# A change to a kernel

A Trainium2 kernel in Tile for eight cores. Each change is traced through the code before it is run; then its result is given, and at the end why.

## The inputs

From the reference program:

~~~python
kernel_name = 'mk_adaln_d2_jaxref_r4_b434e5'
~~~

The reference program's inputs, by name, type and shape, before any split over the cores:

~~~text
L0_attn_hidden_states: bfloat16 [4, 1024, 256]
L0_attn_Wq: bfloat16 [256, 256]
L0_attn_Wk_down: bfloat16 [64, 256]
L0_attn_Wv_down: bfloat16 [64, 256]
L0_attn_q_to_latent: bfloat16 [16, 16, 64]
L0_attn_v_up: bfloat16 [16, 64, 16]
L0_attn_Wout: bfloat16 [256, 256]
L0_ffn_Wr: bfloat16 [256, 16]
L0_ffn_br: bfloat16 [16]
L0_ffn_W1: bfloat16 [16, 256, 256]
L0_ffn_b1: bfloat16 [16, 256]
L0_ffn_g1: bfloat16 [16, 256]
L0_ffn_be1: bfloat16 [16, 256]
L0_ffn_W2: bfloat16 [16, 256, 256]
L0_ffn_b2: bfloat16 [16, 256]
L0_c: bfloat16 [4, 256]
L0_wmod: bfloat16 [256, 1536]
L1_attn_w_qkv: bfloat16 [768, 256]
L1_attn_w_proj: bfloat16 [256, 256]
L1_attn_b_proj: bfloat16 [256]
L1_attn_w_dwc: bfloat16 [256, 3]
L1_attn_b_dwc: bfloat16 [256]
L1_ffn_router_w: bfloat16 [256, 8]
L1_ffn_router_b: bfloat16 [8]
L1_ffn_expert_w: bfloat16 [8, 256, 256]
L1_ffn_expert_b: bfloat16 [8, 256]
L1_c: bfloat16 [4, 256]
L1_wmod: bfloat16 [256, 1536]
~~~

## The kernel

This version passes the check below. Parts that the changes do not touch are left out, as marked.

~~~python
import contextlib
import numpy as np
import ml_dtypes
import concourse.bass as bass
from concourse import mybir
from concourse.kernels.custom_comms.mesh import tile_mesh_allgather_device
BF = mybir.dt.bfloat16
F32 = mybir.dt.float32
I32 = mybir.dt.int32
ACTF = mybir.ActivationFunctionType
ALU = mybir.AluOpType
AX = mybir.AxisListType
GROUPS = [list(range(8))]
def input_shard_spec():
    pair = ("core_a", "core_b")
    return {
        "L0_attn_hidden_states": (pair, None, None),
        "L0_c": (pair, None),
        "L1_c": (pair, None),
    }
AFTER = (
    "t3 b0 t3 b0 t3 b0 t3 b0 b0 b0 b0 t3 b0 t3 b0 a1 a1 b0 b0 b0 b0 a1 b0 b0 a1 c1 b0 a1 flag a1 c1 b0 a1 c1 if b0 a1 "
    "b1 k0 b1 b1 b1 b1 b1 k0 b1 b1 b1 b1 k0 b1 b1 k0 b1 b1 k0 b1 k0 b1 b1").split()
def _const_tables():
    p = np.arange(128)
    i = np.arange(64)
    tab = np.zeros((2, 64, 192), np.float32)
    for c in range(2):
        tab[c, p[1:64], p[1:64]] = 1.0
        tab[c, 0, 64:128] = 1.0 - c
        tab[c, :, 128:192] = -1e30 * (i[None, :] < i[:, None])
        tab[c, 0, 128:192] = -1e30
    tab = np.concatenate([tab, tab], axis=1)
    com = np.zeros((128, 456), np.float32)
    com[:, 0:128] = np.eye(128)
    com[:, 128:256] = p[:, None] < p[None, :]
    com[:, 256:264] = p[:, None] // 16 == np.arange(8)[None, :]
    com[:, 264:328] = np.arange(1, 65)[None, :]
    com[:, 328:456] = 1.0
    den = np.zeros((128, 4, 128), np.float32)
    bcs = np.zeros((128, 4, 128), np.float32)
    for q in range(4):
        for hq in range(4):
            den[32 * hq + 16, q, 32 * hq + 8 * q:32 * hq + 8 * q + 8] = 1.0
            bcs[32 * hq + 8 * q, q, 32 * hq:32 * hq + 32] = 1.0
    com = np.concatenate([com, den.reshape(128, -1), bcs.reshape(128, -1)], axis=1)
    return tab.astype(ml_dtypes.bfloat16), com.astype(ml_dtypes.bfloat16)
def kernel(tc, ins, outs):
    nc = tc.nc
    out = outs[0]
    V, A, G, PE, SY = nc.vector, nc.scalar, nc.gpsimd, nc.tensor, nc.sync
    tab_np, com_np = _const_tables()
    tab_d = nc.inline_tensor(tab_np, name="parity_table")
    com_d = nc.inline_tensor(com_np, name="common_table")
    def after(inst, *firsts):
        for f in firsts:
            tc.add_manual_dep(inst.ins, f.ins.name, mybir.DependencyInfo(mybir.DependencyClass.NoSync, mybir.DependencyReason.DATA),
                              reason="keep the activation tables apart")
    with contextlib.ExitStack() as es:
        W = es.enter_context(tc.tile_pool(name="w", bufs=1))
        S = es.enter_context(tc.tile_pool(name="s", bufs=3))
        PS = es.enter_context(tc.tile_pool(name="ps", bufs=2, space=bass.MemoryType.PSUM))
        def pbig():
            return PS.tile([128, 2, 512], F32, name="pbig", tag="big", bufs=2)
        def pmid(name="pmid"):
            return PS.tile([128, 512], F32, name=name, tag="mid", bufs=2)
        def pacc(name="pacc"):
            return PS.tile([128, 512], F32, name=name, tag="acc", bufs=2)
        def bfv(ps):
            return ps.bitcast(BF)
        cT = W.tile([128, 2, 2], BF, name="cT")
        wmod = W.tile([128, 2, 2, 1536], BF, name="wmod")
        def load_c(eng, ly):
            eng.dma_start(out=cT[:, ly, :], in_=ins["L%d_c" % ly][0, :].rearrange("(c p) -> p c", p=128))
        def load_wmod(eng, ly, lo, hi):
            eng.dma_start(out=wmod[:, ly, :, lo:hi], in_=ins["L%d_wmod" % ly][:, lo:hi].rearrange("(c p) m -> p c m", p=128))
        pid = SY.partition_id()
        par = SY.snap(pid % 2)
        load_c(A, 0)
        com = W.tile([128, 1480], BF, name="com")
        A.dma_start(out=com[:, 0:456], in_=com_d[:, 0:456])
        load_wmod(A, 0, 0, 512)
        ident = com[:, 0:128]
        upper = com[:, 128:256]
        hmask = com[:, 256:264]
        iota1 = com[:, 264:328]
        ones = com[:, 328:456]
        densel = com[:, 456:968].rearrange("p (q x) -> p q x", q=4)
        bcsel = com[:, 968:1480].rearrange("p (q x) -> p q x", q=4)
        hid = ins["L0_attn_hidden_states"][0].rearrange("(j t c p) e -> c t p j e", t=2, c=2, p=64)
        xo = W.tile([128, 4, 256], BF, name="xo")
        xt = W.tile([128, 4, 256], BF, name="xt")
        for dst, pr in ((xo, par), (xt, 1 - par)):
            for t in range(2):
                SY.dma_start(out=dst[64 * t:64 * t + 64], in_=hid[bass.ds(pr, 1)][0, t])
        mask = W.tile([128, 192], BF, name="mask")
        SY.dma_start(out=mask[:], in_=tab_d[bass.ds(par, 1)][0])
        wk_nat = W.tile([128, 256], BF, name="wk_nat")
        A.dma_start(out=wk_nat[0:64, :], in_=ins["L0_attn_Wk_down"][:, :])
        A.dma_start(out=wk_nat[64:128, :], in_=ins["L0_attn_Wk_down"][:, :])
        wq_nat = W.tile([128, 2, 256], BF, name="wq_nat")
        A.dma_start(out=wq_nat[:], in_=ins["L0_attn_Wq"][:, :].rearrange("(c p) e -> p c e", p=128))
        q2l = W.tile([128, 2, 64], BF, name="q2l")
        A.dma_start(out=q2l[:], in_=ins["L0_attn_q_to_latent"][:, :, :].rearrange("(c h) d l -> (h d) c l", c=2))
        wv_nat = W.tile([64, 256], BF, name="wv_nat")
        SY.dma_start(out=wv_nat[:], in_=ins["L0_attn_Wv_down"][:, :])
        vup = W.tile([64, 16, 16], BF, name="vup")
        SY.dma_start(out=vup[:], in_=ins["L0_attn_v_up"][:, :, :].rearrange("h l d -> l h d"))
        SY.dma_start(out=com[:, 456:1480], in_=com_d[:, 456:1480])
        load_wmod(SY, 0, 512, 1536)
        wout_nat = W.tile([128, 2, 256], BF, name="wout_nat")
        SY.dma_start(out=wout_nat[:], in_=ins["L0_attn_Wout"][:, :].rearrange("(c p) e -> p c e", p=128))
        wr = W.tile([128, 2, 16], BF, name="wr")
        SY.dma_start(out=wr[:], in_=ins["L0_ffn_Wr"][:, :].rearrange("(c p) e -> p c e", p=128))
        brow = W.tile([128, 16], BF, name="brow")
        G.memset(brow[:], 0.0)
        SY.dma_start(out=brow[0:1, :], in_=ins["L0_ffn_br"][:].unsqueeze(0))
        b12 = W.tile([128, 3, 256], BF, name="b12")
        G.memset(b12[:], 0.0)
        SY.dma_start(out=b12[0:16, 0, :], in_=ins["L0_ffn_b1"][:, :])
        SY.dma_start(out=b12[0:16, 1, :], in_=ins["L0_ffn_b2"][:, :])
        SY.dma_start(out=b12[0:16, 2, :], in_=ins["L0_ffn_be1"][:, :])
        w1 = W.tile([128, 2, 16, 256], BF, name="w1")
        w2 = W.tile([128, 2, 16, 256], BF, name="w2")
        for wt, nm in ((w1, "L0_ffn_W1"), (w2, "L0_ffn_W2")):
            for e4 in range(4):
                es_ = slice(4 * e4, 4 * e4 + 4)
                for c in range(2):
                    SY.dma_start(out=wt[:, c, es_], in_=ins[nm][es_, 128 * c:128 * c + 128, :].rearrange("e p h -> p e h"))
        G1 = W.tile([128, 8, 256], BF, name="G1")
        for ei in range(2):
            SY.dma_start(out=G1[64 * ei:64 * ei + 64], in_=ins["L0_ffn_g1"][ei:16:2, :].unsqueeze(0).to_broadcast([64, 8, 256]))
        load_c(SY, 1)
        load_wmod(SY, 1, 0, 1536)
        wqkv_nat = W.tile([128, 6, 256], BF, name="wqkv_nat")
        SY.dma_start(out=wqkv_nat[:], in_=ins["L1_attn_w_qkv"][:, :].rearrange("(c p) e -> p c e", p=128))
        wp_nat = W.tile([128, 2, 256], BF, name="wp_nat")
        SY.dma_start(out=wp_nat[:], in_=ins["L1_attn_w_proj"][:, :].rearrange("(c p) e -> p c e", p=128))
        bprow = W.tile([1, 256], BF, name="bprow")
        SY.dma_start(out=bprow[:], in_=ins["L1_attn_b_proj"][:].unsqueeze(0))
        wdw = W.tile([128, 2, 3], BF, name="wdw")
        SY.dma_start(out=wdw[:], in_=ins["L1_attn_w_dwc"][:, :].rearrange("(c p) k -> p c k", p=128))
        bdw = W.tile([128, 2], BF, name="bdw")
        SY.dma_start(out=bdw[:], in_=ins["L1_attn_b_dwc"][:].rearrange("(c p) -> p c", p=128))
        rw = W.tile([128, 2, 8], BF, name="rw")
        SY.dma_start(out=rw[:], in_=ins["L1_ffn_router_w"][:, :].rearrange("(c p) e -> p c e", p=128))
        rbrow = W.tile([1, 8], BF, name="rbrow")
        SY.dma_start(out=rbrow[:], in_=ins["L1_ffn_router_b"][:].unsqueeze(0))
        we = W.tile([128, 2, 8, 256], BF, name="we")
        for c in range(2):
            SY.dma_start(out=we[:, c], in_=ins["L1_ffn_expert_w"][:, 128 * c:128 * c + 128, :].rearrange("e p h -> p e h"))
        eb = W.tile([8, 256], BF, name="eb")
        SY.dma_start(out=eb[:], in_=ins["L1_ffn_expert_b"][:, :])
        vid = V.partition_id()
        vpar = V.snap(vid % 2)
        vpeer = V.snap((vid // 2) * 2 + (1 - vpar))
        mhalf = W.tile([128, 16], F32, name="mhalf")
        G.memset(mhalf[:], -0.5)
        sel16 = W.tile([128, 16, 64], BF, name="sel16")
        iotaE = W.tile([128, 64, 16], BF, name="iotaE")
        last_pow = [None]
        def layernorm(xs, n, tag):
            st = S.tile([128, n, 6], F32, name="st" + tag, tag="st%d" % n)
            mv = S.tile([128, n, 2], F32, name="mv" + tag, tag="mv%d" % n)
            rs = S.tile([128, n], F32, name="rs" + tag, tag="rs%d" % n)
            for i, x in enumerate(xs):
                V.bn_stats(out=st[:, i, :], in_=x)
                V.bn_aggr(out=mv[:, i, :], in_=st[:, i, :])
            V.tensor_scalar(out=rs[:], in0=mv[:, :, 1], scalar1=1e-5, scalar2=None, op0=ALU.add)
            last_pow[0] = G.tensor_tensor(out=rs[:], in0=rs[:], in1=mhalf[:, 0:n], op=ALU.pow)
            return mv, rs
        def norm_apply(dst, x, mv, rs, i):
            V.tensor_scalar(out=dst, in0=x, scalar1=mv[:, i, 0:1], scalar2=rs[:, i:i + 1], op0=ALU.subtract, op1=ALU.mult)
        mods = W.tile([128, 2, 6, 2], F32, name="mods")
        sc = W.tile([128, 2, 2], BF, name="sc")
        gmod = W.tile([128, 2, 2, 2], F32, name="gmod")
        gbc = W.tile([128, 2, 256], F32, name="gbc")
        def silu_c(ly):
            th = S.tile([128, 2], F32, name="th")
            A.activation(out=th[:], in_=cT[:, ly, :], func=ACTF.Tanh, scale=0.5)
            V.tensor_scalar(out=th[:], in0=th[:], scalar1=1.0, scalar2=0.5, op0=ALU.add, op1=ALU.mult)
            V.tensor_tensor(out=sc[:, ly, :], in0=th[:], in1=cT[:, ly, :], op=ALU.mult)
        def mod_cols(ly, ks):
            pm = pmid("modp")
            for k in ks:
                for cc in range(2):
                    col = 2 * k + cc
                    for kc in range(2):
                        PE.matmul(pm[:, col:col + 1], lhsT=wmod[:, ly, kc, col * 128:(col + 1) * 128],
                                  rhs=sc[:, ly, kc:kc + 1], start=(kc == 0), stop=(kc == 1))
            k0 = ks[0]
            V.tensor_copy(out=mods[:, ly, k0:k0 + len(ks), :].rearrange("p a b -> p (a b)"), in_=pm[:, 2 * k0:2 * (k0 + len(ks))])
            for k in ks:
                if k in (1, 4):
                    V.tensor_scalar(out=mods[:, ly, k, :], in0=mods[:, ly, k, :], scalar1=1.0, scalar2=None, op0=ALU.add)
        def gate_vec(ly):
            src = mods[:, ly, 2:6:3, :]
            sg = S.tile([128, 2, 2], F32, name="sg")
            ab = S.tile([128, 2, 2], F32, name="ab")
            V.tensor_scalar(out=sg[:], in0=src, scalar1=0.0, scalar2=2.0, op0=ALU.is_ge, op1=ALU.mult)
            V.scalar_tensor_tensor(out=ab[:], in0=sg[:], scalar=-1.0, in1=src, op0=ALU.add, op1=ALU.mult)
            V.tensor_scalar(out=ab[:], in0=ab[:], scalar1=0.25, scalar2=None, op0=ALU.max)
            V.scalar_tensor_tensor(out=gmod[:, ly], in0=sg[:], scalar=-1.0, in1=ab[:], op0=ALU.add, op1=ALU.mult)
        def gate_rows(ly):
            hi = S.tile([128, 2], BF, name="ghi")
            lo = S.tile([128, 2], F32, name="glo")
            V.tensor_copy(out=hi[:], in_=gmod[:, ly, 1, :])
            V.tensor_tensor(out=lo[:], in0=gmod[:, ly, 1, :], in1=hi[:], op=ALU.subtract)
            dg = S.tile([128, 2, 2, 128], BF, name="dg", bufs=1)
# ... lines 210 to 221 left out
        AT_cm = tc.tile_pool(name="at", bufs=1)
        AT = AT_cm.__enter__()
        hT = AT.tile([128, 2, 8, 2, 64], BF, name="hT")
        def ln0(j):
# ... lines 226 to 228 left out
            for o, src in enumerate((xo, xt)):
                xn = S.tile([128, 256], BF, name="xn0", bufs=4)
# ... lines 231 to 238 left out
        bd = AT.tile([128, 2, 8, 64], BF, name="bd", tag="bdwos")
# ... lines 240 to 242 left out
        wkT = AT.tile([128, 2, 128], BF, name="wkT")
# ... lines 244 to 246 left out
        V.tensor_scalar(out=wkT[:], in0=bfv(pk)[:, 0:256].rearrange("p (a b) -> p a b", a=2), scalar1=0.125,
                        scalar2=None, op0=ALU.mult)
        wql = AT.tile([128, 2, 1024], BF, name="wql", tag="wqlpw")
# ... lines 250 to 258 left out
        wv = AT.tile([128, 2, 256], BF, name="wv")
# ... lines 260 to 266 left out
        kT = AT.tile([128, 8, 128], BF, name="kT")
        qT = AT.tile([128, 8, 512], BF, name="qT")
        vv = AT.tile([128, 8, 16, 32], BF, name="vv")
        G.memset(vv[:, :, :, 16:32], 0.0)
        G.memset(vv[:, :, :, 16:17], 1.0)
        def make_k(half):
            pk2 = pmid("pk2")
            for cc in range(2):
                PE.matmul(pk2[:], lhsT=wkT[:, cc, :], rhs=hT[:, cc, 4 * half:4 * half + 4].rearrange("p a b c -> p (a b c)"),
                          start=(cc == 0), stop=(cc == 1))
            V.tensor_copy(out=kT[:, 4 * half:4 * half + 4, :].rearrange("p a b -> p (a b)"), in_=pk2[:])
        def make_q(hp, eng):
            pq = pmid("pq")
            for cc in range(2):
                PE.matmul(pq[:].rearrange("p (a b) -> p a b", a=8), lhsT=wql[:, cc, hp * 128:(hp + 1) * 128],
                          rhs=hT[:, cc, :, 0, :], start=(cc == 0), stop=(cc == 1))
            if eng is A:
                A.copy(out=qT[:, hp, :], in_=pq[:])
            else:
                V.tensor_copy(out=qT[:, hp, :], in_=pq[:])
        def make_v(k, eng):
            pvv = pmid("pvv")
            for kk in range(2):
                for cc in range(2):
                    PE.matmul(pvv[:, kk * 256:(kk + 1) * 256], lhsT=hT[:, cc, k + kk].rearrange("p a b -> p (a b)"),
                              rhs=wv[:, cc, :], start=(cc == 0), stop=(cc == 1))
            o_ = vv[:, k:k + 2, :, 0:16]
            i_ = pvv[:].rearrange("p (k a b) -> p k a b", k=2, a=16)
            if eng is A:
                A.copy(out=o_, in_=i_)
            else:
                V.tensor_copy(out=o_, in_=i_)
        woT = AT.tile([128, 4, 256], BF, name="woT")
        wrs = W.tile([128, 2, 16], BF, name="wrs")
        rbias = W.tile([128, 16], F32, name="rbias")
        def small_weights():
            mod_cols(0, (2, 3, 4, 5))
            gate_vec(0)
            wos = AT.tile([128, 2, 512], BF, name="wos", tag="bdwos")
# ... lines 306 to 314 left out
            sbb = W.tile([128, 2, 128], BF, name="sbb")
# ... lines 316 to 331 left out
        x1 = W.tile([128, 4, 256], F32, name="x1")
        recs = AT.tile([128, 4, 128], BF, name="recs")
        g3 = W.tile([128, 10], F32, name="g3")
# ... lines 335 to 337 left out
        def spawn(gen, delay=0, prio=1, name=None):
            clock[1] += 1
            tasks.append([clock[0] + delay, prio, clock[1], gen, name])
        def advance(name, n=1):
            for t in [t for t in tasks if t[4] == name]:
                for _ in range(n):
                    try:
                        next(t[3])
                    except StopIteration:
                        tasks.remove(t)
                        return
# ... lines 349 to 378 left out
        def tile_tail(j, av):
            osb = S.tile([128, 4, 128], BF, name="osb", bufs=2)
# ... lines 381 to 384 left out
                PE.matmul(dnm[:, 0:128], lhsT=densel[:, q, :], rhs=osb[:, q, :], start=(q == 0), stop=(q == 3))
            rec = recs[:, j, :]
            with nc.allow_low_precision("bf16 reciprocal feeds a bf16 product"):
                V.reciprocal(out=rec, in_=dnm[:, 0:128])
            yield 2
            prb = pmid("prb").rearrange("p (q x) -> p q x", q=4)
            for q in range(4):
                PE.matmul(prb[:, q, :], lhsT=bcsel[:, q, :], rhs=rec, start=True, stop=True)
            hdT = S.tile([128, 4, 128], BF, name="hdT", bufs=2)
            V.tensor_tensor(out=hdT[:], in0=osb[:], in1=prb, op=ALU.mult)
            yield 1
            py = pmid("py")
            for q in range(4):
                PE.matmul(py[:, 0:256], lhsT=hdT[:, q, :], rhs=woT[:, q, :], start=(q == 0), stop=(q == 3))
            V.tensor_tensor(out=x1[:, j, :], in0=py[:, 0:256], in1=xo[:, j, :], op=ALU.add)
            bits = rec.bitcast(mybir.dt.int16)
            g, t = j // 2, j % 2
            if t == 0:
                xn2s[g] = AT.tile([128, 2, 256], BF, name="xn2", bufs=2)
                lgs[g] = S.tile([128, 2, 16], F32, name="lg", bufs=2)
            xn2, lg = xn2s[g], lgs[g]
            mv, rs = layernorm([x1[:, j, :]], 1, "b")
            norm_apply(xn2[:, t, :], x1[:, j, :], mv, rs, 0)
            yield 3
            ptx = pmid("ptx")
            for cc in range(2):
                PE.transpose(bfv(ptx)[:, cc * 128:(cc + 1) * 128], xn2[:, t, cc * 128:(cc + 1) * 128], ident)
            h2T = S.tile([128, 2, 128], BF, name="h2T")
            V.tensor_copy(out=h2T[:].rearrange("p a b -> p (a b)"), in_=bfv(ptx)[:, 0:256])
            yield 1
            plg = pmid("plg")
            for cc in range(2):
                PE.matmul(plg[:, 0:16], lhsT=h2T[:, cc, :], rhs=wrs[:, cc, :], start=(cc == 0), stop=(cc == 1))
            V.tensor_tensor(out=lg[:, t, :], in0=plg[:, 0:16], in1=rbias[:], op=ALU.add)
            V.tensor_reduce(out=g3[:, j:j + 1], in_=bits, axis=AX.X, op=ALU.max)
            V.tensor_reduce(out=g3[:, 4 + j:5 + j], in_=bits, axis=AX.X, op=ALU.min)
            if j == 1:
                spawn(ffn_a(0), 0, 1, "a0")
            yield 1
        units = []
        for j in range(4):
            nb = 2 * j + 2
            for q in range(4):
                items = []
                for hp in range(2):
                    blocks = list(range(nb)) if hp == 0 else [nb - 2, nb - 1] + list(range(nb - 2))
                    for k in blocks:
                        items.append((hp, k, 64 if k == nb - 1 else 128))
                chunks, cur, used = [], [], 0
                for it in items:
                    if used + it[2] > 512:
                        chunks.append(cur)
                        cur, used = [], 0
                    cur.append(it)
                    used += it[2]
                chunks.append(cur)
                units.append((j, q, chunks))
        last_exp, late = [None], [None]
        def attention():
            acc = {}
            for j, q, chunks in units:
                nb = 2 * j + 2
                if q == 0:
                    acc[j] = pacc("av").rearrange("p (q x) -> p q x", q=4)
                pos, place = 0, {}
                for ci, ch in enumerate(chunks):
                    if ci == 0:
                        while 4 * j + q >= 3 and 4 * j + q - 3 not in av_done:
                            clock[0] += 1
                            run_due(2)
                    yield (j, q, ci)
                    if ci == 0:
                        pt_ = AT.tile([128, 2, 2 * 960 + 64], BF, name="pt", bufs=3)
                    st = pbig()
                    n = 0
                    for hp, k, w_ in ch:
                        for hh in range(2):
                            PE.matmul(st[:, hh, n:n + w_], lhsT=kT[64 * hh:64 * hh + 64, k, :],
                                      rhs=qT[64 * hh:64 * hh + 64, 2 * q + hp, 128 * j + 128 - w_:128 * j + 128],
                                      start=True, stop=(k < nb - 2))
                        if k >= nb - 2:
                            for hh in range(2):
                                PE.matmul(st[:, hh, n:n + 64], lhsT=mask[64 * hh:64 * hh + 64, 0:128],
                                          rhs=mask[64 * hh:64 * hh + 64, 128:192], start=False, stop=True)
                        place[(hp, k)] = pos + n
                        n += w_
                    last_exp[0] = A.activation(out=pt_[:, :, pos:pos + n], in_=st[:, :, 0:n], func=ACTF.Exp)
                    pos += n
                spawn(unit_av(j, q, pt_, place, acc[j]), 2, 0, "u")
        F = AT
        x2 = W.tile([128, 4, 256], F32, name="x2")
        pmv = W.tile([128, 2, 2, 16], BF, name="pmv")
        fouts, touts, yas = {}, {}, {}
        def ffn_a(g):
            xn2, lg = xn2s[g], lgs[g]
            m8 = S.tile([128, 2, 8], F32, name="m8", bufs=2)
            for t in range(2):
                V.max(out=m8[:, t, :], in_=lg[:, t, :])
            sel = S.tile([128, 2, 16], BF, name="sel", bufs=2)
            V.tensor_tensor(out=sel[:], in0=lg[:], in1=m8[:, :, 1:2].to_broadcast([128, 2, 16]), op=ALU.is_ge)
            yield 2
            pcs = pmid("pcs")
            PE.matmul(pcs[:, 0:16], lhsT=upper, rhs=sel[:, 0, :], start=True, stop=True)
            PE.matmul(pcs[:, 16:32], lhsT=ones, rhs=sel[:, 0, :], start=True, stop=False)
            PE.matmul(pcs[:, 16:32], lhsT=upper, rhs=sel[:, 1, :], start=False, stop=True)
            dd = S.tile([128, 2], F32, name="dd", bufs=2)
            V.tensor_tensor(out=dd[:], in0=m8[:, :, 0], in1=m8[:, :, 1], op=ALU.subtract)
            tau = S.tile([128, 2], F32, name="tau", bufs=2)
            A.activation(out=tau[:], in_=dd[:], func=ACTF.Tanh, scale=0.5)
            V.scalar_tensor_tensor(out=pmv[:, g], in0=pcs[:, 0:32].rearrange("p (t e) -> p t e", t=2), scalar=1.0, in1=sel[:],
                                   op0=ALU.add, op1=ALU.mult)
            Pm = F.tile([128, 2, 64, 16], BF, name="Pm", bufs=1)
            Pw = F.tile([128, 2, 64, 16], BF, name="Pw", tag="wqlpw", bufs=1)
            for t in range(2):
                V.tensor_tensor(out=Pm[:, t], in0=iotaE[:], in1=pmv[:, g, t:t + 1, :].to_broadcast([128, 64, 16]), op=ALU.is_equal)
            yield 3
            w2g = S.tile([128, 2], F32, name="w2g", bufs=2)
            V.tensor_scalar(out=w2g[:], in0=tau[:], scalar1=-0.5, scalar2=0.5, op0=ALU.mult, op1=ALU.add)
            eq1 = S.tile([128, 2, 16], F32, name="eq1", bufs=2)
            V.tensor_tensor(out=eq1[:], in0=lg[:], in1=m8[:, :, 0:1].to_broadcast([128, 2, 16]), op=ALU.is_ge)
            V.tensor_tensor(out=eq1[:], in0=eq1[:], in1=tau[:].unsqueeze(2).to_broadcast([128, 2, 16]), op=ALU.mult)
            wgt = S.tile([128, 2, 16], BF, name="wgt", bufs=2)
            wgf = S.tile([128, 2, 16], F32, name="wgf", bufs=2)
            V.tensor_tensor(out=wgf[:], in0=sel[:], in1=w2g[:].unsqueeze(2).to_broadcast([128, 2, 16]), op=ALU.mult)
            V.tensor_tensor(out=wgt[:], in0=wgf[:], in1=eq1[:], op=ALU.add)
            wgT0 = F.tile([16, 256], BF, name="wgT0", bufs=2)
            xg = F.tile([128, 2, 16, 64], BF, name="xg", bufs=1)
            z = F.tile([128, 8, 256], BF, name="z", bufs=2)
            dr = F.tile([128, 8, 128], BF, name="dr", bufs=2)
            PT = F.tile([128, 8, 2, 128], BF, name="PT", bufs=2)
            fouts[g] = (z, PT, dr, wgT0, xg)
            touts[g] = (PT, wgT0, wgt, Pw)
            if g == 0:
                spawn(ffn_t(0), 2, 1, "c0")
            for half in range(2):
                for cc in range(2):
                    pg = pmid("pg")
                    for t in range(2):
                        PE.matmul(pg[:], lhsT=xn2[:, t, cc * 128:(cc + 1) * 128],
                                  rhs=Pm[:, t, :, 8 * half:8 * half + 8].rearrange("p s e -> p e s"), start=(t == 0), stop=(t == 1))
                    src = pg[:].rearrange("p (a b) -> p a b", a=8)
                    if cc == 0 or g == 0:
                        V.tensor_scalar(out=xg[:, cc, 8 * half:8 * half + 8, :], in0=src, scalar1=mods[:, 0, 4, cc:cc + 1],
                                        scalar2=mods[:, 0, 3, cc:cc + 1], op0=ALU.mult, op1=ALU.add)
                    else:
                        A.activation(out=xg[:, cc, 8 * half:8 * half + 8, :], in_=src, func=ACTF.Identity,
                                     scale=mods[:, 0, 4, cc:cc + 1], bias=mods[:, 0, 3, cc:cc + 1])
                for t in range(2):
                    if t == half:
                        V.tensor_tensor(out=Pw[:, t], in0=Pm[:, t], in1=wgt[:, t:t + 1, :].to_broadcast([128, 64, 16]), op=ALU.mult)
                yield 1
            V.tensor_reduce(out=g3[:, 8 + g:9 + g], in_=pmv[:, g].rearrange("p a b -> p (a b)"), axis=AX.X, op=ALU.max)
            for p2 in range(4):
                ph = pmid("ph")
                for q in range(2):
                    PE.matmul(ph[:, q * 256:(q + 1) * 256], lhsT=sel16[:, 4 * p2 + 2 * q:4 * p2 + 2 * q + 2, :].rearrange("p a b -> p (a b)"),
                              rhs=b12[:, 0, :], start=(q == 0), stop=False, skip_group_check=True)
                    for cc in range(2):
                        for ei in range(2):
                            e = 4 * p2 + 2 * q + ei
                            o_ = ph[64 * ei:64 * ei + 64, q * 256:(q + 1) * 256]
                            PE.matmul(o_, lhsT=xg[:, cc, e, :], rhs=w1[:, cc, e, :], start=False, stop=(cc == 1),
                                      tile_position=(0, 64 * ei), skip_group_check=True)
                mv, rs = layernorm([ph[:, 0:256], ph[:, 256:512]], 2, "c")
                for q in range(2):
                    zi = V.scalar_tensor_tensor(out=z[:, 2 * p2 + q, :], in0=ph[:, q * 256:(q + 1) * 256], scalar=mv[:, q, 0:1],
                                           in1=G1[:, 2 * p2 + q, :], op0=ALU.subtract, op1=ALU.mult)
                    G.tensor_tensor(out=dr[:, 2 * p2 + q, :], in0=ident, in1=rs[:, q:q + 1].to_broadcast([128, 128]), op=ALU.mult)
                if g == 1:
                    late[0] = zi
                yield 1
            yield 1
        def ffn_t(g):
            PT, wgT0, wgt, Pw = touts[g]
            pgt = (pacc if g else pmid)("pgt")
            for t in range(2):
                PE.transpose(bfv(pgt)[0:16, 128 * t:128 * t + 128], wgt[:, t, :], ident)
            A.copy(out=wgT0[:], in_=bfv(pgt)[0:16, 0:256])
            yield 1
            for hf in range(2):
                ptp = (pacc if g else pmid)("ptp")
                for pr in range(4):
                    for t in range(2):
                        o_ = (pr * 2 + t) * 128
                        for ei in range(2):
                            PE.transpose(bfv(ptp)[64 * ei:64 * ei + 64, o_:o_ + 128], Pw[:, t, :, 8 * hf + 2 * pr + ei], ident,
                                         tile_position=(0, 64 * ei))
                if g == 1:
                    A.copy(out=PT[:, 4 * hf:4 * hf + 4].rearrange("p a b c -> p (a b c)"), in_=bfv(ptp)[:, 0:1024])
                else:
                    V.tensor_copy(out=PT[:, 4 * hf:4 * hf + 4].rearrange("p a b c -> p (a b c)"), in_=bfv(ptp)[:, 0:1024])
                yield 1
        def ffn_b(g):
            z, PT, dr, wgT0, _ = fouts[g]
            yb_ = []
            pzs, as_, yes = {}, {}, {}
            def first(p2):
                pzs[p2] = pbig()
                pz = pzs[p2][:, 0, :]
                pzv = pz.rearrange("p (q c x) -> p q c x", q=2, c=2)
                for q in range(2):
                    p_ = 2 * p2 + q
                    for cc in range(2):
                        PE.matmul(pzv[:, q, cc, :], lhsT=b12[:, 2, cc * 128:(cc + 1) * 128],
                                  rhs=sel16[:, 2 * p_:2 * p_ + 2, :].rearrange("p a b -> p (a b)"), start=True, stop=False)
                        PE.matmul(pzv[:, q, cc, :], lhsT=z[:, p_, cc * 128:(cc + 1) * 128], rhs=dr[:, p_, :], start=False, stop=True)
                as_[p2] = S.tile([128, 2, 2, 2, 64], BF, name="a")
                gl = A.activation(out=as_[p2][:].rearrange("p q c e x -> p (q c e x)"), in_=pz, func=ACTF.Gelu)
                after(gl, last_exp[0])
            def second(p2, q):
                pzz = pzs[p2]
                for cc in range(2):
                    for ei in range(2):
                        PE.matmul(pzz[64 * ei:64 * ei + 64, 1, q * 256:(q + 1) * 256], lhsT=as_[p2][:, q, cc, ei, :],
                                  rhs=w2[:, cc, 4 * p2 + 2 * q + ei, :], start=(cc == 0), stop=(cc == 1),
                                  tile_position=(0, 64 * ei), skip_group_check=True)
                if q == 0:
                    return
                yes[p2] = S.tile([128, 2, 256], BF, name="ye")
                A.copy(out=yes[p2][:].rearrange("p a b -> p (a b)"), in_=pzz[:, 1, :])
            def third(p2):
                if p2 == 0:
                    yb_.append(pacc("ya"))
                    yas[g] = yb_[0]
                ya = yb_[0]
                if p2 == 0:
                    for t in range(2):
                        PE.matmul(ya[:, t * 256:(t + 1) * 256], lhsT=wgT0[:, 128 * t:128 * t + 128], rhs=b12[0:16, 1, :],
                                  start=(t == 0), stop=False, skip_group_check=True)
                for q in range(2):
                    for t in range(2):
                        PE.matmul(ya[:, t * 256:(t + 1) * 256], lhsT=PT[:, 2 * p2 + q, t, :], rhs=yes[p2][:, q, :],
                                  start=False, stop=(p2 == 3 and q == 1), skip_group_check=True)
            for f, *p2 in ((first, 0), (first, 1), (second, 0, 0), (second, 0, 1), (second, 1, 0), (second, 1, 1), (third, 0),
                           (first, 2), (third, 1), (first, 3), (second, 2, 0), (second, 2, 1), (second, 3, 0), (second, 3, 1),
                           (third, 2), (third, 3)):
                f(*p2)
                yield 1
            ya = yb_[0]
            for t in range(2):
                tmp = S.tile([128, 256], F32, name="ytmp", bufs=2)
                o_ = V.tensor_tensor(out=tmp[:], in0=ya[:, 256 * t:256 * t + 256], in1=gbc[:, 0, :], op=ALU.mult)
                if late[0] is not None:
                    after(o_, late[0])
                V.tensor_tensor(out=x2[:, 2 * g + t, :], in0=tmp[:], in1=x1[:, 2 * g + t, :], op=ALU.add)
            yield 1
        fli = W.tile([1, 1], I32, name="fli")
        def guard_flag():
            bad = W.tile([128, 10], BF, name="bad")
            V.tensor_scalar(out=bad[:, 0:4], in0=g3[:, 0:4], scalar1=16256.0 + 80 * 128, scalar2=None, op0=ALU.is_gt)
            V.tensor_scalar(out=bad[:, 4:8], in0=g3[:, 4:8], scalar1=16256.0 - 80 * 128, scalar2=None, op0=ALU.is_lt)
            V.tensor_scalar(out=bad[:, 8:10], in0=g3[:, 8:10], scalar1=64.5, scalar2=None, op0=ALU.is_gt)
            pfl = pmid("pfl")
            PE.matmul(pfl[0:1, 0:10], lhsT=ones[:, 0:1], rhs=bad[:], start=True, stop=True)
            fl = W.tile([1, 1], F32, name="fl")
            V.tensor_reduce(out=fl[:], in_=pfl[0:1, 0:10], axis=AX.X, op=ALU.add)
            V.tensor_copy(out=fli[:], in_=fl[:])
        def guard_if():
            flv = nc.values_load(fli[0:1, 0:1], min_val=0, max_val=1280)
            with tc.If(flv > 0):
                guarded_layer0()
        def guarded_layer0():
            cut = AT.tile([128, 2, 2 * 960 + 64], BF, name="gcut", tag="pt", bufs=3)
            cutv = cut[:].rearrange("p a b -> p (a b)")[:, 0:1792]
            G.memset(cutv[:, 0:1024], 0.0)
            G.memset(cutv[:, 1024:1792], -1e30)
            G.memset(cutv[0:64, 896:1024], -1e30)
            pdg = pmid("gdg")
            for t in range(2):
                PE.matmul(pdg[64 * t:64 * t + 64, 0:128], lhsT=mask[0:64, 128:192], rhs=mask[0:64, 0:128], start=True, stop=True,
                          tile_position=(0, 64 * t))
                V.tensor_copy(out=cutv[64 * t:64 * t + 64, 768 + 128 * t:896 + 128 * t], in_=pdg[64 * t:64 * t + 64, 0:128])
            wk = AT.tile([128, 2, 2 * 960 + 64], BF, name="gwk", tag="pt", bufs=3)
            wk2 = AT.tile([128, 2, 2 * 960 + 64], BF, name="gwk2", tag="pt", bufs=3)
            sm = wk[:].bitcast(F32).rearrange("p a b -> p (a b)")[:, 0:1024]
            pr, prT = wk2[:, 0, 0:1024], wk2[:, 1, 0:1024]
            acc = F.tile([128, 4, 256], F32, name="gacc", tag="PT", bufs=2)
            h2f = F.tile([128, 2, 512], BF, name="h2f", tag="Pm", bufs=1)
            zb = F.tile([128, 8, 128], BF, name="gzb", tag="dr", bufs=2)
            zf = F.tile([128, 8, 256], BF, name="gzf", tag="z", bufs=2)[:].bitcast(F32).rearrange("p a b -> p (a b)")
            gt = zf[:, 0:64].rearrange("p (a b) -> p a b", a=4)
            op = S.tile([128, 16, 32], BF, name="gop", tag="ye")
            G.memset(op[:], 0.0)
            qh = zb[:, 0, :]
            vh = zb[:, 1:3, :].rearrange("p x y -> p (x y)").rearrange("p (a b c) -> p a b c", a=2, b=8)
            sc2 = zf[:, 64:68]
            hdT = S.tile([128, 4, 128], BF, name="ghdT", tag="hdT", bufs=2)
            h2T = S.tile([128, 2, 128], BF, name="gh2T", tag="h2T")
            xs = zf[:, 320:832].rearrange("p (a b) -> p a b", a=2)
            xn = AT.tile([128, 2, 256], BF, name="gxn", tag="xn2", bufs=2)
            lg = zf[:, 128:144]
            m8 = zf[:, 160:168]
            dd = zf[:, 192:194]
            with tc.For_i(0, 4, 1) as j:
                with tc.For_i(0, 8, 1) as hp:
                    V.tensor_copy(out=qh, in_=qT[:, bass.ds(hp, 1), bass.ds(j * 128, 128)].rearrange("p a b -> p (a b)"))
                    for hh in range(2):
                        V.tensor_copy(out=vh[:, hh], in_=vv[:, :, bass.ds(hp * 2 + hh, 1), 0:16].rearrange("p k a b -> p k (a b)"))
                    for hh in range(2):
                        hr = slice(64 * hh, 64 * hh + 64)
                        st = pbig()
                        for x in range(2):
                            PE.matmul(st[:, x, :], lhsT=qh[hr, :], rhs=kT[hr, 4 * x:4 * x + 4, :].rearrange("p a b -> p (a b)"),
                                      start=True, stop=True)
                        V.tensor_tensor(out=sm, in0=st[:].rearrange("p a b -> p (a b)"), in1=cutv[:, bass.ds(768 - j * 256, 1024)], op=ALU.add)
                        V.tensor_reduce(out=sc2[:, hh:hh + 1], in_=sm, axis=AX.X, op=ALU.max, negate=True)
                        A.activation(out=pr, in_=sm, func=ACTF.Exp, bias=sc2[:, hh:hh + 1], accum_out=sc2[:, 2 + hh:3 + hh])
                        ptr = pmid("gptr")
# ... lines 693 to 723 left out
                V.tensor_tensor(out=lg, in0=plg[:, 0:16], in1=rbias[:], op=ALU.add)
                V.max(out=m8, in_=lg)
                V.tensor_tensor(out=dd[:, 0:1], in0=m8[:, 0:1], in1=m8[:, 1:2], op=ALU.subtract)
                A.activation(out=dd[:, 0:1], in_=dd[:, 0:1], func=ACTF.Tanh, scale=0.5)
# ... lines 728 to 737 left out
            with tc.For_i(0, 16, 1) as e:
                for i, nm in enumerate(("b1", "g1", "be1", "b2")):
                    SY.dma_start(out=rv[:, i, :], in_=ins["L0_ffn_" + nm][bass.ds(e, 1), :].to_broadcast([128, 256]))
                V.tensor_copy(out=w1e, in_=w1[:, :, bass.ds(e, 1), :].rearrange("p c a b -> p c (a b)"))
# ... lines 742 to 744 left out
                for j in range(4):
# ... lines 746 to 753 left out
                    zz = S.tile([128, 2, 256], BF, name="gzz", tag="ye")
# ... lines 755 to 758 left out
                    ga = S.tile([128, 2, 128], BF, name="gga", tag="h2T")
# ... lines 760 to 772 left out
        def l1_alloc():
            E = W.tile([128, 6144], BF, name="l1e", tag="wmod")
            l1t["hh1"] = E[:, 0:1024].rearrange("p (c x) -> p c x", c=2)
            l1t["xn"] = E[:, 1024:2048].rearrange("p (j x) -> p j x", j=4)
            l1t["v1"] = E[:, 2048:3136].rearrange("p (j a b) -> p j a b", j=4, a=16)
            l1t["kn"] = E[:, 3136:4160].rearrange("p (j a b) -> p j a b", j=4, a=16)
            l1t[0] = E[:].bitcast(F32)[:, 2080:2848].rearrange("p (a b) -> p a b", a=3)
            l1t[1] = W.tile([128, 3, 256], F32, name="l1s", tag="wqkv_nat")
            l1t["kvp"] = pacc("kvp")
            G.memset(l1t["v1"][:, :, :, 16:17], 1.0)
        def l1_group(g):
# ... lines 784 to 800 left out
            for t in range(2):
# ... lines 802 to 805 left out
                r, r2, k3 = l1t[t][:, 0, :], l1t[t][:, 1, :], l1t[t][:, 2, :]
                V.tensor_scalar(out=r, in0=pkv[:, 0:256], scalar1=0.0, scalar2=1e-6, op0=ALU.max, op1=ALU.add)
                A.activation(out=r2, in_=r, func=ACTF.Square)
                A.copy(out=l1t["v1"][:, j, :, 0:16], in_=pkv[:, 256:512].rearrange("p (a b) -> p a b", a=16))
                V.tensor_tensor(out=k3, in0=r, in1=r2, op=ALU.mult)
                ks = S.tile([128, 16], F32, name="ks")
                V.tensor_reduce(out=ks[:], in_=k3.rearrange("p (a b) -> p a b", a=16), axis=AX.X, op=ALU.add)
                kr = S.tile([128, 16], F32, name="kr")
                V.reciprocal(out=kr[:], in_=ks[:])
# ... lines 815 to 824 left out
        wqT = W.tile([128, 2, 768], BF, name="wqT")
        wps = W.tile([128, 3, 2, 256], BF, name="wps")
        bias_bc = W.tile([128, 256], F32, name="bias_bc")
        def l1_weights():
# ... lines 829 to 842 left out
            wsc = W.tile([128, 2, 3], F32, name="wsc")
            V.tensor_copy(out=wsc[:], in_=wdw[:])
            V.tensor_scalar(out=wsc[:, :, 1], in0=wsc[:, :, 1], scalar1=1.0, scalar2=None, op0=ALU.add)
            wpg = W.tile([128, 2, 256], BF, name="wpg")
            for oc in range(2):
                G.tensor_scalar(out=wpg[:, oc, :], in0=wp_nat[:, oc, :], scalar1=gmod[:, 1, 0, oc:oc + 1], scalar2=None, op0=ALU.mult)
            wpT = W.tile([128, 2, 256], BF, name="wpT")
# ... lines 850 to 858 left out
            bdb = W.tile([128, 2, 128], BF, name="bdb")
            V.tensor_copy(out=bdb[:], in_=bdw[:].unsqueeze(2).to_broadcast([128, 2, 128]))
            bpc = W.tile([128, 2], F32, name="bpc")
# ... lines 862 to 865 left out
            dgb = W.tile([128, 2, 128], BF, name="dgb")
# ... lines 867 to 877 left out
        with tc.manual_schedule(engines={mybir.EngineType.PE}):
# ... lines 879 to 905 left out
            for name in ("a0", "c0"):
                while any(t[4] == name for t in tasks):
                    advance(name)
            spawn(ffn_b(0), name="b0")
            makers = {"a1": lambda: ffn_a(1), "b1": lambda: ffn_b(1), "c1": lambda: ffn_t(1), "k0": lambda: l1_group(0)}
            for step in AFTER:
                if step == "flag":
                    guard_flag()
                elif step == "if":
                    guard_if()
                else:
                    if step in makers:
                        spawn(makers.pop(step)(), name=step)
                    advance(step)
            for name in ("t3", "l", "b0", "a1", "c1", "k0", "b1"):
                while any(t[4] == name for t in tasks):
                    advance(name)
        AT_cm.__exit__(None, None, None)
        F2 = es.enter_context(tc.tile_pool(name="f", bufs=1, reuse_waits="tile"))
        S2 = es.enter_context(tc.tile_pool(name="s2", bufs=3, reuse_waits="tile"))
        hh1, kvp = l1t["hh1"], l1t["kvp"]
        x2b = F2.tile([128, 4, 256], F32, name="x2b")
        def add_bias(j):
            return G.tensor_tensor(out=x2b[:, j, :], in0=x2[:, j, :], in1=bias_bc[:], op=ALU.add)
# ... lines 930 to 934 left out
        halo = F2.tile([128, 2, 2, 8], BF, name="halo")
        V.tensor_copy(out=halo[:], in_=hh1.rearrange("p c (w x) -> p c x w", x=64)[:, :, 0:64:63, :])
        halos = F2.tile([128, 8, 32], BF, name="halos")
# ... lines 938 to 940 left out
        r3 = F2.tile([128, 2, 528], BF, name="r3")
# ... lines 942 to 947 left out
        kvm = F2.tile([128, 2, 8, 17], F32, name="kvm")
        V.tensor_tensor(out=kvm[:], in0=kvp[:, 0:272].rearrange("p (h a b) -> p h a b", h=2, a=8),
                        in1=hmask.unsqueeze(1).unsqueeze(3).to_broadcast([128, 2, 8, 17]), op=ALU.mult)
        kvc = F2.tile([128, 2, 17], F32, name="kvc")
        V.tensor_reduce(out=kvc[:], in_=kvm[:].rearrange("p h a b -> p h b a"), axis=AX.X, op=ALU.add)
        kvs = F2.tile([128, 8, 34], F32, name="kvs")
        tile_mesh_allgather_device(tc, kvs[:], kvc[:].rearrange("p a b -> p (a b)"), "R p f -> S p R f", replica_groups=GROUPS)
        for oc in range(2):
            r = S2.tile([128, 512], F32, name="r", tag="f512a", bufs=2)
            r2 = S2.tile([128, 512], F32, name="r2", tag="f512b", bufs=2)
            V.tensor_scalar(out=r[:], in0=pq[:, oc, :], scalar1=0.0, scalar2=1e-6, op0=ALU.max, op1=ALU.add)
            A.activation(out=r2[:], in_=r[:], func=ACTF.Square)
            V.tensor_tensor(out=r3[:, oc, 0:512], in0=r[:], in1=r2[:], op=ALU.mult)
        hx = F2.tile([128, 2, 16], BF, name="hx")
        V.tensor_copy(out=hx[:].rearrange("p a b -> p (a b)"), in_=halos[:, bass.ds(vpeer, 1), :].rearrange("p a b -> p (a b)"))
# ... lines 963 to 967 left out
        rx = S.tile([128, 2, 16], F32, name="rx", bufs=1)
        V.tensor_scalar(out=rx[:], in0=pqx[:, 0:32].rearrange("p (a b) -> p a b", a=2), scalar1=0.0, scalar2=1e-6,
                        op0=ALU.max, op1=ALU.add)
        rx2 = S.tile([128, 2, 16], F32, name="rx2", bufs=1)
        V.tensor_tensor(out=rx2[:], in0=rx[:], in1=rx[:], op=ALU.mult)
        V.tensor_tensor(out=r3[:, :, 512:528], in0=rx[:], in1=rx2[:], op=ALU.mult)
        kvt = F2.tile([128, 2, 17], F32, name="kvt")
        V.tensor_tensor(out=kvt[:].rearrange("p a b -> p (a b)"), in0=kvc[:].rearrange("p a b -> p (a b)"),
                        in1=kvs[:, bass.ds(vpeer, 1), :].rearrange("p a b -> p (a b)"), op=ALU.add)
        kvb = F2.tile([128, 2, 8, 17], BF, name="kvb")
        V.tensor_scalar(out=kvt[:, :, 16], in0=kvt[:, :, 16], scalar1=1e-6, scalar2=None, op0=ALU.add)
        V.tensor_tensor(out=kvb[:], in0=kvt[:].unsqueeze(2).to_broadcast([128, 2, 8, 17]),
                        in1=hmask.unsqueeze(1).unsqueeze(3).to_broadcast([128, 2, 8, 17]), op=ALU.mult)
        oo = F2.tile([128, 2, 8, 66], BF, name="oo")
        ox = F2.tile([128, 2, 2, 9], BF, name="ox")
        G.memset(ox[:], 0.0)
        def ratio_nd(lo, n, m):
            pn = pbig()
            for t in range(m):
                for hc in range(2):
                    PE.matmul(pn[0:n, t, 136 * hc:136 * hc + 136], lhsT=r3[:, hc, lo + t * 128:lo + t * 128 + n],
                              rhs=kvb[:, hc].rearrange("p a b -> p (a b)"), start=True, stop=True)
            return pn
        def ratio_div(pn, n, m):
            pnv = pn[0:n, 0:m, 0:272].rearrange("p t (h b) -> p t h b", h=16)
            dnr = S2.tile([128, 2, 16], F32, name="dnr")
            V.reciprocal(out=dnr[0:n, 0:m], in_=pnv[:, :, :, 16])
            ot = S2.tile([128, 2, 16, 16], BF, name="ot")
            V.tensor_tensor(out=ot[0:n, 0:m], in0=pnv[:, :, :, 0:16],
                            in1=dnr[0:n, 0:m].unsqueeze(3).to_broadcast([n, m, 16, 16]), op=ALU.mult)
            return ot
        def ratio_t(ot, n, m):
            pto = pmid("pto")
            tv = bfv(pto)[:, 0:512].rearrange("p (h t x) -> p h t x", h=2, t=2)
            for t in range(m):
                otf = ot[0:n, t].rearrange("p a b -> p (a b)")
                for hc in range(2):
                    PE.transpose(tv[:, hc, t, 0:n], otf[:, 128 * hc:128 * hc + 128], ident[0:n, 0:n])
            return tv
# ... lines 1007 to 1012 left out
        V.tensor_copy(out=ox[:, :, 0, 0:8], in_=tx[:, :, 0, 0:8])
        V.tensor_copy(out=ox[:, :, 1, 1:9], in_=tx[:, :, 0, 8:16])
        V.tensor_copy(out=oo[:, :, :, 65], in_=ox[:, :, 0, bass.ds(vpar, 8)])
        V.tensor_copy(out=oo[:, :, :, 0], in_=ox[:, :, 1, bass.ds(vpar, 8)])
# ... lines 1017 to 1026 left out
        x3 = F2.tile([128, 4, 256], F32, name="x3")
        h4T = F2.tile([128, 2, 512], BF, name="h4T")
        wgT = F2.tile([8, 512], BF, name="wgT")
        ob = F2.tile([128, 4, 256], BF, name="ob")
        every = [F2.tile([128, 8, 256], BF, name="every%d" % j) for j in range(4)]
        ov = out[:, :, :].rearrange("b (j t c p) e -> j t p b c e", t=2, c=2, p=64)
        xn4s, msks, gates = {}, {}, {}
        def conv(hf):
# ... lines 1035 to 1045 left out
            xn4s[hf] = S2.tile([128, 2, 256], BF, name="xn4", bufs=2)
            for t in range(2):
                norm_apply(xn4s[hf][:, t, :], x3[:, 2 * hf + t, :], mv, rs, t)
        def route_t(hf):
            hs_ = slice(256 * hf, 256 * hf + 256)
            ptx = pmid("ptx")
            tv = bfv(ptx)[:, 0:512].rearrange("p (c x) -> p c x", c=2)
            for t in range(2):
                for cc in range(2):
                    PE.transpose(tv[:, cc, 128 * t:128 * t + 128], xn4s[hf][:, t, cc * 128:(cc + 1) * 128], ident)
            A.activation(out=h4T[:, 0, hs_], in_=tv[:, 0, :], func=ACTF.Identity, scale=mods[:, 1, 4, 0:1], bias=mods[:, 1, 3, 0:1])
            V.tensor_scalar(out=h4T[:, 1, hs_], in0=tv[:, 1, :], scalar1=mods[:, 1, 4, 1:2], scalar2=mods[:, 1, 3, 1:2],
                            op0=ALU.mult, op1=ALU.add)
        def route(hf):
# ... lines 1060 to 1066 left out
            mx = S.tile([128, 2], F32, name="mx", bufs=2)
            V.tensor_reduce(out=mx[:], in_=lgv, axis=AX.X, op=ALU.max)
            msk = S.tile([128, 2, 8], BF, name="msk", bufs=2)
            V.tensor_tensor(out=msk[:], in0=lgv, in1=mx[:].unsqueeze(2).to_broadcast([128, 2, 8]), op=ALU.is_ge)
            l0 = S.tile([128, 2, 8], F32, name="l0", bufs=2)
            V.tensor_tensor(out=l0[:], in0=lgv, in1=mx[:].unsqueeze(2).to_broadcast([128, 2, 8]), op=ALU.subtract)
            ex = S.tile([128, 2, 8], F32, name="ex", bufs=2)
            A.activation(out=ex[:], in_=l0[:], func=ACTF.Exp)
            sm = S.tile([128, 2], F32, name="sm", bufs=2)
            V.tensor_reduce(out=sm[:], in_=ex[:], axis=AX.X, op=ALU.add)
            gate = S.tile([128, 2], F32, name="gate", bufs=2)
            V.reciprocal(out=gate[:], in_=sm[:])
            msks[hf], gates[hf] = msk, gate
        def mask_rows(hf):
            pwt = pmid("pwt1")
            for t in range(2):
                PE.transpose(bfv(pwt)[0:8, t * 128:(t + 1) * 128], msks[hf][:, t, :], ident)
            V.tensor_copy(out=wgT[:, 256 * hf:256 * hf + 256], in_=bfv(pwt)[0:8, 0:256])
        def pick(hf, e2):
# ... lines 1086 to 1090 left out
            wb = S2.tile([128, 2, 256], BF, name="wb")
            A.copy(out=wb[:], in_=pb.rearrange("p a t x -> p a (t x)"))
            hs = S2.tile([128, 2, 2, 256], BF, name="hs")
# ... lines 1094 to 1097 left out
        def apply(hf, e2, hs, yb):
            for ei in range(2):
                for t in range(2):
                    for cc in range(2):
                        PE.matmul(yb[:, t * 256:(t + 1) * 256], lhsT=hs[:, ei, cc, t * 128:(t + 1) * 128], rhs=we[:, cc, 2 * e2 + ei, :],
                                  start=(e2 == 0 and ei == 0 and t == 0 and cc == 0), stop=False, skip_group_check=True)
        cc_ = es.enter_context(tc.collective(replica_groups=GROUPS, shared_outs=[e_[:] for e_ in every], sems=4))
        def finish(hf, yb):
# ... lines 1106 to 1108 left out
            tmp = S2.tile([128, 2, 256], F32, name="ytmp", bufs=2)
# ... lines 1110 to 1149 left out
~~~

## The check

Each version is built for the chip and then run in the instruction-level simulator with its race detector on. The run must end, and the outputs must be finite and agree with the reference within bounds. A version can fail by a data race, a semaphore race, a deadlock, NaN or inf, wrong values, a read of memory that it has not written, or a refusal by the build. The simulator fills memory that was never written with NaN and refuses most reads of bytes that still belong to an earlier tile. Tile gives a tile its slot at its first write; tiles of one tag take their slots in the order in which the code first writes them, while other ready work may be reordered; a deadlock over slots is found when the kernel is built. The race detector takes semaphore waits and drains, with what follows from them, as order. Queue order serves between TensorE's matmuls and transposes, except in the row-tile case below; on another engine it does not order a compute instruction's write after an earlier compute instruction's read, whatever the distance. It also counts as data races, when nothing orders them, two engines on one PSUM bank and 32-partition quadrant, reads included; two matmuls from different row tiles of one tiling mode into one bank and quadrant; and two Pool instructions in which different Q7 cores both read or both write the same 16 partitions, the cores being counted from each operand's start partition. A wait on an engine's compute instruction covers its earlier compute instructions. Most reads of SBUF or PSUM bytes last written under another tensor's name are refused, padding included.

## Change 1, to the kernel above

~~~diff
--- before.py
+++ after.py
@@ -19,8 +19,8 @@
         "L1_c": (pair, None),
     }
 AFTER = (
-    "t3 b0 t3 b0 t3 b0 t3 b0 b0 b0 b0 t3 b0 t3 b0 a1 a1 b0 b0 b0 b0 a1 b0 b0 a1 c1 b0 a1 flag a1 c1 b0 a1 c1 if b0 a1 "
-    "b1 k0 b1 b1 b1 b1 b1 k0 b1 b1 b1 b1 k0 b1 b1 k0 b1 b1 k0 b1 k0 b1 b1").split()
+    "t3 b0 t3 b0 t3 b0 t3 b0 b0 b0 b0 t3 b0 t3 b0 a1 a1 b0 b0 b0 b0 a1 b0 b0 a1 c1 flag a1 b0 a1 c1 if "
+    "b1 a1 c1 a1 b0 b1 k0 b1 b1 k0 b1 b1 k0 b1 k0 b1 b1 b1 b1 b1 k0 b1 b1 k0 b1 b1 b1").split()
 def _const_tables():
     p = np.arange(128)
     i = np.arange(64)
~~~

### Trace

1. The diff has one hunk, the `AFTER` string. No tile, shape, tag or semaphore line changes.
   - `flag` moves ahead of one `a1`.
   - `if` now precedes the 17th `b0` and the third `c1`, and also `a1` numbers 7 and 8.
   - `b1` and `k0` are reordered.
   - Touched through order: `g3`, `bad`, `pfl`, `fli`, `x2`, `ya` (tag "acc"), `PT`, `Pw`, `z`, `dr`, and the slots that `guarded_layer0` takes.

2. How the string drives the generators. Each step calls `advance(step)`, which does one `next`, running to the next `yield`. The first `a1` step creates `ffn_a(1)` through `spawn(makers.pop(step)(), name=step)`, which only appends to `tasks`. It gets no progress before that step.

3. Yields of `ffn_a(1)`:
   - `next` 1 ends at `yield 2`.
   - `next` 2 ends at `yield 3`, with `pmv` and `Pm` written.
   - `next` 3 and 4 are the two trips of `for half in range(2)`.
   - `next` 5 begins with `V.tensor_reduce(out=g3[:, 8 + g:9 + g], ...)`, which for g=1 is column 9, and then runs p2=0.
   - `next` 6, 7 and 8 are p2=1, 2 and 3.

4. Where `flag` falls.
   - Before: `a1 a1`, then `a1` (3), `a1` (4), `c1 b0 a1` (5), `flag`. Column 9 is emitted before the guard.
   - After: `a1 a1`, then `a1` (3), `b0 b0 a1` (4), `c1 flag`, `a1` (5). Only four advances come before `flag`, so the reduce is emitted after it.

5. Does `guard_flag` read column 9? `V.tensor_scalar(out=bad[:, 8:10], in0=g3[:, 8:10], scalar1=64.5, ...)` reads columns 8 and 9. Column 8 was written in `ffn_a(0)`, since "a0" is drained before the loop. Columns 0 to 3 and 4 to 7 come from `tile_tail`.

6. Could column 9 have another writer? `g3 = W.tile([128, 10], F32, name="g3")` is in a bufs=1 pool, and no printed line clears it. Lines 335 to 337 directly after it are left out, and nothing is assumed about them. The printed writers are three reduces, and only the one for g=1 reaches column 9.

7. Could Tile move the reduce ahead of the read? Dependencies follow the traced order. The read is traced first, so the later reduce becomes a write after a read and is held behind it. Both are on VectorE in any case. The read therefore meets unwritten bytes on every schedule.

8. Would it fail visibly? The unwritten cells hold NaN. A compare of NaN with 64.5 may give a finite 0, so `fli` could stay plausible and no NaN need reach an output. The check nevertheless counts a read of never-written memory as a failure in itself, which points at that class rather than at NaN or wrong values.

9. Is the t3 part of the flag complete? All six `t3` steps keep their place before `flag`, so columns 0 to 7 stand as before.

10. Slots at `if`. `gacc` has tag "PT" with bufs=2 and needs the first `PT` free. Its last reader is `third(3)` in `b0` step 16. In the new string, 15 `b0` steps come before `flag` and the 16th before `if`, so that closes. `gzf` and `gzb` need the first `z` and `dr`, last read in `first(3)` at step 10. `h2f` needs `Pm` of g=1, last read by `next` 4. Each closes on those lines.

11. `Pw` is still read by the third `c1` after `if`. The definitions of `w1e` and `rv` are in omitted lines, so whether one takes "wqlpw" stays open.

12. "acc" banks: `ya` of g=0 holds one of two slots until `b0` step 17, while `ptp` rotates through the other. `k0`, which allocates `kvp`, follows that step, and the first `b1` takes only `pbig`. No wait cycle appears in the printed lines.

13. `x2` rows 0 and 1 are now written after `if`. What the guarded branch writes at its end is left out. With the flag at 0 the branch is skipped and the values agree. The `late[0]` edge now points at the p2=3 `zi`, which is already traced, so it closes.

14. Weighing. The read of `g3[:, 9:10]` before its only printed writer is certain on every schedule. In the simulation it comes before any consequence of the moved `if`. The open slot question in step 11 ranks below it. Forecast: refusal of a read of never-written memory, in `guard_flag`.

Verdict before the run: it reads memory that it has not written, or goes out of bounds (chance of passing: 6 in 100).

### Result

The version read memory that it had not written, or went out of bounds.

~~~text
concourse.bass_interp.WorkerFailure: Worker process crashed during simulation: 1 (exit code 1), 2 (exit code 1), 3 (exit code 1), 4 (exit code 1), 5 (exit code 1), 6 (exit code 1), 7 (exit code 1), 8 (exit code 1)
Worker 1 raised RuntimeError: Attempt to read data for sbuf tensor g3_329 (id: 74) accessed memory that's partially uninitialized
(The other workers' errors are in this exception's `raised`, and on stderr.)
~~~

## Trying a fix

Steps 3 to 7 already found this fault. The message names `g3_329`: its column 9 has its printed write in the fifth `a1`, while `guard_flag` reads it after four. The repair must put `flag` behind that fifth `a1`; the early `if` and the reordered `b1` and `k0` can stay.

~~~diff
--- before.py
+++ after.py
@@ -20,5 +20,5 @@
     }
 AFTER = (
-    "t3 b0 t3 b0 t3 b0 t3 b0 b0 b0 b0 t3 b0 t3 b0 a1 a1 b0 b0 b0 b0 a1 b0 b0 a1 c1 flag a1 b0 a1 c1 if "
+    "t3 b0 t3 b0 t3 b0 t3 b0 b0 b0 b0 t3 b0 t3 b0 a1 a1 b0 b0 b0 b0 a1 b0 b0 a1 c1 a1 flag b0 a1 c1 if "
     "b1 a1 c1 a1 b0 b1 k0 b1 b1 k0 b1 b1 k0 b1 k0 b1 b1 b1 b1 b1 k0 b1 b1 k0 b1 b1 b1").split()
 def _const_tables():
~~~

All ten columns of `g3` are then written before `flag`, and `flag` still comes before `if`, so `fli` is ready. The step counts do not change. The remaining risk is a second fault that the first one hid: a left-out tile of the guarded branch may want the slot of `Pw`, which the third `c1` still reads, or `k0` may want a third "big" slot while `b1` holds two. The printed lines settle neither, so the odds are only moderately good. Chance of passing: 62 in 100.

The patched version passed the check.

The run confirms that the read is now of written cells and that the build finds no slot deadlock; the patched version was not run on a chip. The patch cures the fault. It gives up the place of `flag` ahead of the fifth `a1`, but keeps it ahead of the 16th `b0`. Moving the `8 + g` reduce into the fourth advance is another place to mend, since `pmv` is complete by the second, so `flag` did not have to move. The forecast's two slot risks were guesses at left-out lines, and the first fault could not have hidden them: a slot deadlock is found when the kernel is built, and change 1 had already been built and had reached the simulation with the same order of the other steps.

## Why change 1 failed

The check refuses a read of never-written bytes, by its own terms. The order comes from the code: `advance` emits only up to the next `yield`, and Tile keeps a read that is traced before a write ahead of it. Before the change, a fifth `a1` stood ahead of `flag` and protected the guard's read.

By the code a chip would be harmed too: the test against 64.5 would use leftover bytes, so an overfull second group could go unguarded or the guarded branch could run needlessly. That is not run.

The trace in hindsight. The forecast was right, by the real cause. Steps 3 to 5 and 7 decided it and hold. Step 1 lists `a1` number 8 as if it had moved, but it already followed `if` before the change.

Step 9 holds as a statement of order, but how far six `t3` steps carry `tile_tail` depends on left-out lines. Against the kernel before change 1, the patched version moves only the 16th `b0` from one side of `flag` to the other, and it passes, which bears out that columns 0 to 7 were written. Step 12's "`k0`, which allocates `kvp`" is a guess: the allocation stands in `l1_alloc`, whose call is not printed.

The patched version keeps the early `if`, with the third `c1` behind it, and the new order of `b1` and `k0`. It built and ran, so the doubt of step 11 brings no slot deadlock. The order of step 13 remains as well; what the guarded branch does to `x2` when taken is not shown.

To carry over. When a change reorders a schedule string that advances generators, count the `yield`s to find which advance emits each producer, and check that every element of a consumer's slice is written before the step that traces the consumer.
